# A change to a kernel

A Trainium2 kernel in raw Bass. Each change is traced through the code before it is run; then its result is given, and at the end why.

## The inputs

From the reference program:

~~~python
kernel_name = 'mk_cond_seq_d4_seqx_r8_7ae296'
~~~

The reference program's inputs, by name, type and shape:

~~~text
x: float32 [32, 128, 144]
cond_1152: float32 [32, 144]
L0_cond_g1: float32 [1]
L0_cond_g2: float32 [1]
L0_cond_qkv_w: float32 [432, 144]
L0_cond_qkv_b: float32 [432]
L0_cond_qg: float32 [1]
L0_cond_kg: float32 [1]
L0_cond_proj_w: float32 [144, 144]
L0_cond_proj_b: float32 [144]
L0_cond_fc1_w: float32 [576, 144]
L0_cond_fc1_b: float32 [576]
L0_cond_fc2_w: float32 [144, 576]
L0_cond_fc2_b: float32 [144]
L0_cond_ada_w: float32 [864, 144]
L0_cond_ada_b: float32 [864]
L1_cond_w_qkv: float32 [144, 432]
L1_cond_b_qkv: float32 [432]
L1_cond_w_proj: float32 [144, 144]
L1_cond_b_proj: float32 [144]
L1_cond_w_fc1: float32 [144, 576]
L1_cond_b_fc1: float32 [576]
L1_cond_w_fc2: float32 [576, 144]
L1_cond_b_fc2: float32 [144]
L1_cond_w_ada: float32 [144, 864]
L1_cond_b_ada: float32 [864]
L2_cond_qkv_w: float32 [144, 432]
L2_cond_qkv_b: float32 [432]
L2_cond_out_w: float32 [144, 144]
L2_cond_out_b: float32 [144]
L2_cond_w1: float32 [144, 576]
L2_cond_b1: float32 [576]
L2_cond_w2: float32 [576, 144]
L2_cond_b2: float32 [144]
L2_cond_ada_w: float32 [144, 864]
L2_cond_ada_b: float32 [864]
L3_cond_qkv_w: float32 [144, 432]
L3_cond_qkv_b: float32 [432]
L3_cond_proj_w: float32 [144, 144]
L3_cond_proj_b: float32 [144]
L3_cond_fc1_w: float32 [144, 576]
L3_cond_fc1_b: float32 [576]
L3_cond_fc2_w: float32 [576, 144]
L3_cond_fc2_b: float32 [144]
L3_cond_ada_w: float32 [144, 864]
L3_cond_ada_b: float32 [864]
~~~

## The kernel

This version passes the check below. Parts that the changes do not touch are left out, as marked.

~~~python
from contextlib import ExitStack
import concourse.bass as bass
from concourse import mybir
F32 = mybir.dt.float32
BF16 = mybir.dt.bfloat16
ALU = mybir.AluOpType
ACT = mybir.ActivationFunctionType
AX_X = mybir.AxisListType.X
LAYERS = 4
KINDS = "aaat"
SEQS, TOK, DIM = 32, 128, 144
HEADS = 16
HD = DIM // HEADS
HIDDEN = 4 * DIM
REM = DIM - 128
COPIES = 7
REM_ROWS = COPIES * REM
MID_ROW, LOW_ROW, BIAS_ROW = 64, 96, 48
GB = 4
GT = GB * TOK
GROUPS = SEQS // GB
QKM = 96
QKT = 2 * DIM // QKM
FCT = 5
FCM = [128, 128, 128, 128, 64]
# ... lines 26 to 28 left out
SCORE_ROWS = 120
MAX_ROW = 126
CH = 4
CHUNKS = HEADS // CH
STEPS = GB * CHUNKS
AHEAD = 3 * CHUNKS
# ... lines 35 to 52 stand in the diff
    flips = ["T1_0", "T1_1"] if nxt else []
    qk = ["QK0", "QK1", "QK2"] if nxt == "a" else []
    tok = ["Q0", "Q1", "Q2", "Q3"] if nxt == "t" else []
    vals = ["V0", "V1"] if nxt == "a" else []
    maxT = ["mT0", "mT1"] if nxt == "a" else []
# ... lines 58 to 68 stand in the diff
    same = [name for name in order[:order.index(use)] if LIN_BANK[name] == bank]
    if same:
# ... lines 71 to 75 left out
W_COLS = 3 * DIM + HIDDEN
ONES = 5 + 1
# ... lines 78 to 85 stand in the diff
    "v_done": 2, "v_ready": 2,
    "score_done": STEPS, "max_done": STEPS, "max_high": GB, "max_low": GB,
    "mT_done": GB, "mT_copied": GB,
# ... lines 89 to 95 stand in the diff
    "qk_rest": QKT, "qk_sq": QKT, "norm_done": 1, "norm_max": 1, "norm_ln": 1, "norm_exp": 1, "norm_y2": 1, "norm_t": 1,
    "norm_y": 1, "spread_done": QKT, "qk_scaled": QKT,
}
PER_GROUP_DMA = {"parts_stored": 3, "stack_loaded": 6, "m_loaded0": 2, "m_loaded1": 2, "m_loaded2": 2,
                 "m_loaded3": 2, "gates_loaded": 2,
# ... lines 101 to 106 stand in the diff
    def plus(self, n):
        return Group(self.base + n, self.reg)
# ... lines 109 to 118 left out
def blocks_kernel(nc, t, out):
    ctx = ExitStack()
    with ctx:
# ... lines 122 to 126 left out
        w_h = [sb(f"w_h{l}", [128, W_COLS]) for l in range(LAYERS)]
        w_h_rem = [sb(f"w_h_rem{l}", [128, W_COLS], BF16) for l in range(LAYERS)]
# ... lines 129 to 135 left out
        neg_half = sb("neg_half", [128, GB])
        stats = [sb(f"stats{i}", [128, GB, 6]) for i in range(2)]
        moments = [sb(f"moments{i}", [128, GB, 2]) for i in range(2)]
        mean_sq = sb("mean_sq", [128, 2, GB])
        var = [sb(f"var{i}", [128, GB]) for i in range(2)]
        rstd = [sb(f"rstd{i}", [128, GB]) for i in range(2)]
        normed = [sb(f"normed{i}", [128, GB, DIM]) for i in range(2)]
        normed_last = [sb(f"normed_last{i}", [128, GB, REM_ROWS]) for i in range(2)]
        mods = [sb(f"mods{i}", [128, 2, GB]) for i in range(2)]
        mods_rem = [sb(f"mods_rem{i}", [REM_ROWS, 2, GB]) for i in range(2)]
        hT = [sb(f"hT{i}", [128, GT]) for i in range(2)]
        hT_last = [sb(f"hT_last{i}", [REM_ROWS, GT]) for i in range(2)]
        hT_rem = [sb(f"hT_rem{i}", [128, GT], BF16) for i in range(2)]
        h_rest = sb("h_rest", [128, GT])
# ... lines 150 to 158 left out
        v_aug = v_room[:, :].rearrange("p (b h r) -> p b h r", b=GB, h=HEADS)
# ... lines 160 to 172 left out
        gelu = sb("gelu", [128, FCT, GT])
# ... lines 174 to 192 left out
        n1 = 2 * n0 + 4 * DIM
# ... lines 194 to 215 left out
        lin = [ps(f"lin{i}") for i in range(2)]
# ... lines 217 to 221 left out
        S = {name: ctx.enter_context(nc.semaphore(name)) for name in [*PER_GROUP, *PER_GROUP_DMA]}
# ... lines 223 to 226 left out
        def need(eng, name, group, k, ago=0):
            unit = 1 if name in PER_GROUP else 16
            if name in TOKEN_ONLY:
                group = group.plus(-FIRST_TOKEN_GROUP)
            n = PER_GROUP[name] if name in PER_GROUP else PER_GROUP_DMA[name]
            value = group.times(unit * n, unit * (n * (1 - ago) + k + 1))
            if group.reg is None and value <= 0:
                return
            eng.wait_ge(S[name], value)
# ... lines 236 to 238 left out
        def layers(eng, body):
            for l in range(LAYERS):
                with eng.Fori(0, GROUPS - 1) as g:
                    body(Group(l * GROUPS, g), l, l)
# ... lines 243 to 249 stand in the diff
            start_with(eng, PER_GROUP_DMA)
            eng.dma_start(cT[:, :], t["cT"][0:128, :]).then_inc(setup["c"], 16)
            eng.dma_start(cT_rem[0:REM, :], t["cT"][128:DIM, :]).then_inc(setup["c"], 16)
# ... lines 253 to 260 left out
            eng.wait_ge(setup["gates_kept"], LAYERS)
# ... lines 262 to 334 left out
        def _(eng):
# ... lines 336 to 360 left out
            def mods_of(J, l, i):
                need(eng, ("h1_ready_act", "h2_ready_act")[i], J, 3, ago=1)
                need(eng, ("h1_ready_dve", "h2_ready_dve")[i], J, 3, ago=1)
                at = J.in_layer(GB)
                name = ("mods1", "mods2")[i]
                eng.tensor_copy(mods[i][:, :, :], mod_main[:, l, 2 * i:2 * i + 2, bass.ds(at, GB)])\
# ... lines 367 to 376 stand in the diff
                    need(eng, "qk_mid", J, T)
                    if T == 0:
                        need(eng, "parts_stored", J, 2, ago=1)
                    eng.tensor_tensor(part_low[:, T, :], qk_rest[:, T, :], part_mid[:, T, :], ALU.subtract)\
                       .then_inc(S["qk_low"], 1)
# ... lines 382 to 399 left out
            def body(G, l, nxt):
# ... lines 401 to 403 left out
                if nxt is not None:
                    mods_of(G.plus(1), nxt, 0)
                    rstd_of(G.plus(1), 0)
                if KINDS[l] == "t":
# ... lines 408 to 416 stand in the diff
            start_with(eng, ("h1_ready_act", "h2_ready_act", "qk_high", "v_ready", "mT_copied", "exp_done",
                             "o_copied", "oT_ready", "gelu_ready", "tok_ready", "tok_exp", "qk_sq", "norm_ln", "norm_exp"))
# ... lines 419 to 424 left out
            for l in range(LAYERS):
                for r in (0, MID_ROW):
                    src = t[f"h_w{l}"][128:DIM, :].rearrange("(o r) n -> o r n", o=1).broadcast_to([3, REM, W_COLS])
                    eng.dma_start(w_stage[l][r:r + 3 * REM, :], src).then_inc(setup["staged"], 16)
# ... lines 429 to 434 left out
                eng.dma_start(w_f2[l][:, 0:4, :], t[f"f2_w{l}"][0:512, :].rearrange("(t p) n -> p t n", p=128))\
                   .then_inc(done, 16)
                eng.dma_start(w_f2[l][0:65, 4, :], t[f"f2_w{l}"][512:HIDDEN + 1, :]).then_inc(done, 16)
# ... lines 438 to 445 left out
            def modulated(J, i, kinds="aa"):
                need(eng, ("mods1", "mods2")[i], J, 1)
# ... lines 448 to 454 stand in the diff
                                   ACT.Identity, bias=mods_rem[i][:, 0, b:b + 1],
                                   scale=mods_rem[i][:, 1, b:b + 1])\
                       .then_inc(S[("h1_ready_act", "h2_ready_act")[i]], 1)
                for b in range(2):
                    eng.activation(hT[i][:, b * TOK:(b + 1) * TOK], bank[:, b * 256:b * 256 + TOK], ACT.Identity,
                                   bias=mods[i][:, 0, b:b + 1], scale=mods[i][:, 1, b:b + 1])\
                       .then_inc(S[("h1_ready_act", "h2_ready_act")[i]], 1)
            def squares(J, T):
                need(eng, "qk_taken", J, T)
                eng.activation(qk_sq[:, T, :], qk_raw[:, T, :], ACT.Square).then_inc(S["qk_sq"], 1)
# ... lines 465 to 470 left out
            def high(J, l, T):
                if T == 0:
                    need(eng, "parts_stored", J, 2, ago=1)
                if l == 0:
                    need(eng, "qk_scaled", J, T)
                    src = qk_fit[:, T, :]
                else:
# ... lines 478 to 492 stand in the diff
                eng.activation(max_T[:, b, :], lin_b[LIN_BANK[f"mT{b}"]][0:2 * HEADS, 0:TOK], ACT.Copy)\
                   .then_inc(S["mT_copied"], 1)
            def copy_o(G, b):
# ... lines 496 to 500 left out
                eng.activation(o_feat[:, b % 2, :], o_bank[b % 2][:, :], ACT.Copy).then_inc(S["o_copied"], 1)
# ... lines 502 to 520 left out
            first = Group(0)
            modulated(first, 0)
            for T in range(QKT):
                squares(first, T)
# ... lines 525 to 531 stand in the diff
                copy_max(G, 2)
                for i in range(STEPS):
                    need(eng, "st_done", G, i)
                    if i >= PBUFS:
                        need(eng, "pv_done", G, i - PBUFS)
                    else:
# ... lines 538 to 552 stand in the diff
                        copy_oT(G, (i - 10) // 4)
                copy_o(G, 3)
            def body(G, l, nxt):
                kinds = KINDS[l] + (KINDS[nxt] if nxt is not None else "-")
# ... lines 557 to 560 left out
                else:
# ... lines 562 to 564 left out
                    copy_oT(G, 1)
# ... lines 566 to 589 stand in the diff
                elif kinds[1] == "t":
# ... lines 591 to 594 left out
        def _(eng):
# ... lines 596 to 639 left out
            for l in range(LAYERS):
# ... lines 641 to 650 left out
                eng.tensor_tensor(w_rest, w_rest, w_parts[:, 1, :], ALU.subtract).then_inc(setup["split"], 1)
# ... lines 652 to 658 left out
            eng.wait_ge(setup["mods_done"], LAYERS + 1)
            eng.tensor_copy(mod_rem[:, :, :, :].rearrange("p l i b -> p (l i b)"), lin[0][0:REM_ROWS, :])\
               .then_inc(setup["mods_kept"], 1)
            eng.wait_ge(setup["split"], 7 * LAYERS)
            eng.memset(k_room[:, :].bitcast(BF16), -1.0).then_inc(setup["ones"], 1)
# ... lines 664 to 702 stand in the diff
                    else:
# ... lines 704 to 713 stand in the diff
                name, k = h_read_by(i, kinds)
                need(eng, name, J, k, ago=1)
                ready = S[("h1_ready_dve", "h2_ready_dve")[i]]
                bank = lin[LIN_BANK[("T1_1", "T2_1")[i]]]
                for b in range(2, 4):
                    c = (b - 2) * 256
                    eng.tensor_scalar(hT_last[i][:, b * TOK:(b + 1) * TOK], bank[0:REM_ROWS, c + TOK:c + 2 * TOK],
                                      mods_rem[i][:, 1, b:b + 1], mods_rem[i][:, 0, b:b + 1], ALU.mult, ALU.add)\
                       .then_inc(ready, 1)
                for b in range(2, 4):
                    c = (b - 2) * 256
# ... lines 725 to 744 stand in the diff
                    need(eng, "qk_scaled", J, QKT - 1, ago=1)
                    need(eng, "qk_sq", J, QKT - 1, ago=1)
                eng.tensor_copy(qk_raw[:, T, :], lin[LIN_BANK[f"QK{T}"]][0:QKM, :]).then_inc(S["qk_taken"], 1)
# ... lines 748 to 771 left out
            def mid(J, l, T):
                need(eng, "qk_high", J, T)
                if T == 0:
                    need(eng, "qk_low", J, QKT - 1, ago=1)
                if l == 0:
                    eng.tensor_tensor(qk_rest[:, T, :], qk_fit[:, T, :], part_high[:, T, :], ALU.subtract)\
                       .then_inc(S["qk_rest"], 1)
                else:
                    eng.tensor_tensor(qk_rest[:, T, :], lin[LIN_BANK[f"QK{T}"]][0:QKM, :],
                                      part_high[:, T, :], ALU.subtract).then_inc(S["qk_taken"], 1)
                need(eng, "qk_rest" if l == 0 else "qk_taken", J, T)
# ... lines 783 to 788 stand in the diff
                if c == 0:
# ... lines 790 to 800 left out
            def divide(G, b):
# ... lines 802 to 812 left out
                eng.tensor_tensor(o_tok[:, b % 2, :].rearrange("p (h d) -> p h d", d=HD), o[:, :, 0:HD],
                                  o_recip[:, b % 2, :].rearrange("p (h r) -> p h r", r=1)
                                  .broadcast_to([128, HEADS, HD]), ALU.mult).then_inc(S["o_normed"], 1)
            def residual(G, h, which):
                done, gated_name, x_name, use = (
# ... lines 818 to 821 left out
                if which == 0:
                    need(eng, "x_mlp", G, h, ago=1)
# ... lines 824 to 830 stand in the diff
                need(eng, gated_name, G, h)
                xs = x[:, bass.ds(G.in_layer(GB) + 2 * h, 2), :].rearrange("p b n -> p (b n)")
                eng.tensor_tensor(xs, xs, gated[:, h, :], ALU.add).then_inc(S[x_name], 1)
# ... lines 834 to 861 left out
            def token_values(J, b):
# ... lines 863 to 868 left out
                eng.tensor_reduce(tok_o[:, b % 2, :], tok_weighted[b % 2].rearrange("p (s k) -> p s k", k=HEADS),
                                  AX_X, ALU.add).then_inc(S["tok_values"], 1)
# ... lines 871 to 876 left out
                eng.tensor_tensor(tok_o[:, 2 + b % 2, :].rearrange("p (h d) -> p h d", d=HD),
                                  tok_o[:, b % 2, :].rearrange("p (h d) -> p h d", d=HD),
                                  tok_small[:, 4 + b % 2, :].rearrange("p (h o) -> p h o", o=1)
                                  .broadcast_to([128, HEADS, HD]), ALU.mult).then_inc(S["tok_normed"], 1)
            eng.wait_ge(setup["x"], 64)
            first = Group(0)
# ... lines 883 to 888 stand in the diff
            fit(first)
# ... lines 890 to 895 left out
            def body(G, l, nxt):
# ... lines 897 to 957 stand in the diff
        def _(eng):
# ... lines 959 to 961 left out
            def bank_of(use, J, this, nxt):
                before, turns = use_before(use, this, nxt)
                if before is not None:
                    _, name, k = LIN_USES[before]
                    need(eng, name, J, k, ago=(use in OF_NEXT) - (before in OF_NEXT) + turns)
                return lin[LIN_BANK[use]]
            eng.wait_ge(setup["silu"], 7)
            for l in range(LAYERS):
# ... lines 970 to 976 left out
                for w in range(2):
# ... lines 978 to 980 left out
                    ins = eng.matmul(o, silu_rem[:, :], w_ada_rem[l][:, c1:c1 + DIM], start=False, stop=True)
                ins.then_inc(setup["mods_done"], 1)
            eng.wait_ge(setup["mods_kept"], 2 * LAYERS)
            eng.matmul(lin[0][0:REM_ROWS, :], copier[:, :], mod_last[:, :, :, :].rearrange("p l i b -> p (l i b)"),
# ... lines 985 to 991 stand in the diff
                    eng.transpose(bank[:, b * 256:b * 256 + TOK], src[:, 0:128], ident[:, :])
                    ins = eng.transpose(bank[0:REM_ROWS, b * 256 + TOK:(b + 1) * 256],
                                        normed_last[i][:, 2 * h + b, :], ident[:, :])
                ins.then_inc(S[("t1_done", "t2_done")[i]], 1)
            def queries_keys(J, l, T, **turn):
                if T == 0:
                    need(eng, "h1_ready_act", J, 3)
                    need(eng, "h1_ready_dve", J, 3)
                bank = bank_of(f"QK{T}", J, **turn)[0:QKM, :]
                cols = slice(W_QK + T * QKM, W_QK + (T + 1) * QKM)
                eng.matmul(bank, w_h[l][:, cols], hT[0][:, :], start=True, stop=False)
                if T == 0:
                    need(eng, "h1_parts", J, 3)
                eng.matmul(bank, w_h_rem[l][:, cols], hT_rem[0][:, :], start=False, stop=True)\
                   .then_inc(S["qk_done"], 1)
# ... lines 1007 to 1020 left out
            def values(J, l, h, **turn):
                bank = bank_of(f"V{h}", J, **turn)
                for b in range(2):
                    tok = slice((2 * h + b) * TOK, (2 * h + b + 1) * TOK)
                    o = bank[:, b * DIM:(b + 1) * DIM]
                    cols = slice(W_V, W_V + DIM)
                    eng.matmul(o, hT[0][:, tok], w_h[l][:, cols], start=True, stop=False)
                    ins = eng.matmul(o, hT_rem[0][:, tok], w_h_rem[l][:, cols], start=False, stop=True)
                ins.then_inc(S["v_done"], 1)
# ... lines 1030 to 1043 left out
            def flip_max(J, b, **turn):
                need(eng, "max_low", J, b)
                bank_of(f"mT{b}", J, **turn)
                eng.transpose(lin_b[LIN_BANK[f"mT{b}"]][0:2 * HEADS, 0:TOK],
                              max_parts[:, b, :, :].rearrange("p i h -> p (i h)"), ident_b[:, :])\
                   .then_inc(S["mT_done"], 1)
# ... lines 1050 to 1083 left out
            def flip_o(G, b, **turn):
                if turn["this"] == "a":
                    need(eng, "o_normed", G, b)
                    src = o_tok[:, b % 2, :]
                else:
                    need(eng, f"mixed{b}", G, 0)
                    src = mixed[:, b, :]
                bank = bank_of(f"OD{b}", G, **turn)
                eng.transpose(bank[:, 0:TOK], src[:, 0:128], ident[:, :])
                eng.transpose(bank[0:REM, TOK:2 * TOK], src[:, 128:DIM], ident[:, :])\
                   .then_inc(S["o_flip_done"], 1)
# ... lines 1095 to 1105 left out
            def project(G, l, h, **turn):
                need(eng, "oT_ready", G, 2 * h + 1)
                bank = bank_of(f"PJ{h}", G, **turn)
                for b in range(2):
                    tok = slice((2 * h + b) * TOK, (2 * h + b + 1) * TOK)
                    o = bank[:, b * DIM:(b + 1) * DIM]
# ... lines 1112 to 1141 stand in the diff
            eng.wait_ge(setup["mods_kept"], 2 * LAYERS + 1)
            eng.wait_ge(setup["gates_kept"], LAYERS)
# ... lines 1144 to 1147 left out
            first = Group(0)
# ... lines 1149 to 1160 left out
            def body(G, l, nxt):
                J = G.plus(1)
                turn = dict(this=KINDS[l], nxt=None if nxt is None else KINDS[nxt])
                this, nxt_kind = turn["this"], turn["nxt"]
                if this == "a":
                    flip_max(G, 2, **turn)
                    for i in range(STEPS + LAG):
                        if i < STEPS:
                            shifted_scores(G, i)
                            if i + AHEAD < STEPS:
# ... lines 1171 to 1187 stand in the diff
                    o_to_tokens(G, 3)
                else:
                    flip_o(G, 0, **turn)
                    flip_o(G, 1, **turn)
# ... lines 1192 to 1204 stand in the diff
                elif nxt_kind == "t":
                    for b in range(GB):
# ... lines 1207 to 1229 stand in the diff
            layers(eng, body)
def kernel(**inputs):
# ... lines 1232 to 1256 left out
        qk, v = full["qkv"][:, :2 * DIM], full["qkv"][:, 2 * DIM:]
# ... lines 1258 to 1271 left out
~~~

## The check

Each version is built for the chip and then run in the instruction-level simulator with its race detector on. The run must end, and the outputs must be finite and agree with the reference within bounds. A version can fail by a data race, a semaphore race, a deadlock, NaN or inf, wrong values, a read of memory that it has not written, or a refusal by the build. The simulator fills memory that was never written with NaN and refuses most reads of bytes that still belong to an earlier tile.

## Change 1, to the kernel above

~~~diff
--- before.py
+++ after.py
@@ -35,18 +35,19 @@
 LAG = 2
 PBUFS = 4
 LIN_USES = {
-    "mT2": (0, "mT_copied", 2),
-    "T1_0": (1, "h1_ready_act", 3), "T1_1": (0, "h1_ready_dve", 3),
-    "mT3": (1, "mT_copied", 3),
-    "QK0": (0, "qk_taken", 0), "QK1": (1, "qk_taken", 1), "QK2": (1, "qk_taken", 2),
-    "OD0": (0, "oT_ready", 0), "OD1": (0, "oT_ready", 1), "OD2": (1, "oT_ready", 2), "OD3": (1, "oT_ready", 3),
+    "mT2": (0, "mT_copied", 2), "mT3": (1, "mT_copied", 3),
+    "T1_0": (0, "h1_ready_act", 3), "T1_1": (1, "h1_ready_dve", 3),
+    "QK0": (1, "qk_taken", 0), "QK1": (1, "qk_taken", 1), "QK2": (0, "qk_taken", 2),
+    "OD0": (0, "oT_ready", 0), "OD1": (1, "oT_ready", 1), "PJ0": (0, "proj_gated", 0),
+    "OD2": (1, "oT_ready", 2), "V0": (0, "v_ready", 0), "T2_0": (1, "h2_ready_act", 3),
+    "OD3": (0, "oT_ready", 3), "PJ1": (0, "proj_gated", 1), "V1": (1, "v_ready", 1),
     "Q0": (0, "tok_ready", 0), "Q1": (1, "tok_ready", 1), "Q2": (0, "tok_ready", 2), "Q3": (1, "tok_ready", 3),
-    "PJ0": (0, "proj_gated", 0), "V0": (0, "v_ready", 0), "PJ1": (1, "proj_gated", 1), "V1": (0, "v_ready", 1),
-    "T2_0": (1, "h2_ready_act", 3), "T2_1": (0, "h2_ready_dve", 3),
-    "F0": (1, "gelu_ready", 0), "F1": (0, "gelu_ready", 1), "F2": (1, "gelu_ready", 2),
-    "F3": (0, "gelu_ready", 3), "F4": (1, "gelu_ready", 4),
-    "M0": (0, "mlp_gated", 0), "mT0": (1, "mT_copied", 0), "M1": (1, "mlp_gated", 1), "mT1": (0, "mT_copied", 1),
+    "M0": (1, "mlp_gated", 0), "T2_1": (0, "h2_ready_dve", 3), "M1": (1, "mlp_gated", 1),
+    "mT0": (0, "mT_copied", 0), "mT1": (0, "mT_copied", 1),
 }
+for _h in range(2):
+    for _T in range(FCT):
+        LIN_USES[f"F{_h}{_T}"] = (_T % 2, "gelu_ready", _h * FCT + _T)
 LIN_BANK = {name: use[0] for name, use in LIN_USES.items()}
 OF_NEXT = {"T1_0", "T1_1", "QK0", "QK1", "QK2", "Q0", "Q1", "Q2", "Q3", "V0", "V1", "mT0", "mT1"}
 def uses_of(this, nxt):
@@ -58,11 +59,12 @@
     if this is None:
         return flips + qk + tok + vals + maxT
     if this == "a":
-        start = ["mT2"] + flips + ["mT3"] + qk[:2] + ["OD0"] + qk[2:] + ["OD1", "OD2", "PJ0", "OD3"]
+        start = ["mT2", "mT3"] + flips + qk[:1] + ["OD0"] + qk[1:] + ["OD1"]
     else:
-        start = ["OD0", "OD1"] + flips + ["OD2", "OD3", "PJ0"]
-    return (start + vals[:1] + ["PJ1"] + vals[1:] + tok + ["T2_0", "T2_1"]
-            + [f"F{T}" for T in range(FCT)] + ["M0"] + maxT[:1] + ["M1"] + maxT[1:])
+        start = ["OD0", "OD1"] + flips
+    hidden = [[f"F{h}{T}" for T in range(FCT)] for h in range(2)]
+    return (start + ["PJ0", "OD2"] + vals[:1] + ["T2_0", "OD3", "PJ1"] + vals[1:] + tok + hidden[0] + ["M0", "T2_1"]
+            + hidden[1] + ["M1"] + maxT)
 def use_before(use, this, nxt):
     order = uses_of(this, nxt)
     bank = LIN_BANK[use]
@@ -78,8 +80,8 @@
 CONSTS = 4 + 1 + QKM // HEADS + 2 + 1 + 1
 PER_GROUP = {
     "n1_stats": GB, "n1_aggr": GB, "n1_var": 3, "n1_rstd": 1, "n1_ready": GB + 1,
-    "n2_stats": GB, "n2_aggr": GB, "n2_var": 3, "n2_rstd": 1, "n2_ready": GB + 1,
-    "h1_parts": 4, "h2_parts": 4,
+    "n2_stats": GB, "n2_aggr": GB, "n2_var": 6, "n2_rstd": 2, "n2_ready": GB + 2,
+    "h1_parts": 4, "h2_parts": 8,
     "t1_done": 2, "t2_done": 2,
     "h1_ready_act": 4, "h1_ready_dve": 4, "h2_ready_act": 4, "h2_ready_dve": 4,
     "qk_done": QKT, "qk_taken": QKT, "qk_high": QKT, "qk_mid": QKT, "qk_low": QKT,
@@ -89,7 +91,7 @@
     "st_done": STEPS, "exp_done": STEPS, "pv_done": STEPS,
     "o_copied": GB, "o_tok_done": GB, "o_recip": GB, "o_normed": GB, "o_flip_done": GB, "oT_ready": GB,
     "proj_done": 2, "proj_gated": 2, "x_attn": 2,
-    "fc1_done": FCT, "gelu_ready": FCT, "fc2_done": 2, "mlp_gated": 2, "x_mlp": 2,
+    "fc1_done": 2 * FCT, "gelu_ready": 2 * FCT, "fc2_done": 2, "mlp_gated": 2, "x_mlp": 2,
     "mods1": 2, "mods2": 2,
     "tok_done": GB, "tok_ready": GB, "tok_prod": GB, "tok_scores": GB, "tok_max": GB, "tok_less": GB,
     "tok_exp": GB, "tok_sum": GB, "tok_recip": GB, "tok_weighted": GB, "tok_values": GB, "tok_normed": GB,
@@ -101,6 +103,18 @@
                  "mixed_stored": 4, "mixed0": 1, "mixed1": 1, "mixed2": 1, "mixed3": 1}
 TOKEN_ONLY = {name for name in [*PER_GROUP, *PER_GROUP_DMA] if name.startswith(("tok_", "mixed"))}
 FIRST_TOKEN_GROUP = KINDS.index("t") * GROUPS
+class Piece:
+    def __init__(self, i, h):
+        n = GB if i == 0 else GB // 2
+        self.seqs = range(h * n, (h + 1) * n)
+        self.here = slice(h * n, (h + 1) * n)
+        self.tokens = slice(h * n * TOK, (h + 1) * n * TOK)
+        self.last_seq = (h + 1) * n - 1
+        self.var = 3 * h
+        self.rstd = h
+        self.normed = h * (n + 1) + n - 1
+        self.ready = h * (n + 1) + n
+        self.parts = 4 * h
 class Group:
     def __init__(self, base, reg=None):
         self.base, self.reg = base, reg
@@ -243,7 +257,7 @@
                 body(Group(l * GROUPS + GROUPS - 1), l, l + 1 if l + 1 < LAYERS else None)
         def h_read_by(i, kinds):
             if i == 1:
-                return "fc1_done", FCT - 1
+                return "fc1_done", 2 * FCT - 1
             return ("v_done", 1) if kinds[0] == "a" else ("tok_done", GB - 1)
         @block.sync
         def _(eng):
@@ -367,10 +381,11 @@
                    .then_inc(S[name], 1)
                 eng.tensor_copy(mods_rem[i][:, :, :], mod_rem[:, l, 2 * i:2 * i + 2, bass.ds(at, GB)])\
                    .then_inc(S[name], 1)
-            def rstd_of(J, i):
-                need(eng, ("n1_var", "n2_var")[i], J, 2)
-                need(eng, ("n1_ready", "n2_ready")[i], J, GB - 1, ago=1)
-                eng.tensor_tensor(rstd[i][:, :], var[i][:, :], neg_half[:, :], ALU.pow)\
+            def rstd_of(J, i, h=0):
+                piece = Piece(i, h)
+                need(eng, ("n1_var", "n2_var")[i], J, piece.var + 2)
+                need(eng, ("n1_ready", "n2_ready")[i], J, piece.normed, ago=1)
+                eng.tensor_tensor(rstd[i][:, piece.here], var[i][:, piece.here], neg_half[:, piece.here], ALU.pow)\
                    .then_inc(S[("n1_rstd", "n2_rstd")[i]], 1)
             def lows(J):
                 for T in range(QKT):
@@ -408,9 +423,12 @@
                     weight(G, 2)
                     weight(G, 3)
                 mods_of(G, l, 1)
-                if nxt is not None and KINDS[nxt] == "a":
+                if nxt and KINDS[nxt] == "a":
                     lows(G.plus(1))
-                rstd_of(G, 1)
+                rstd_of(G, 1, 0)
+                rstd_of(G, 1, 1)
+                if nxt == 0:
+                    lows(G.plus(1))
             layers(eng, body)
         @block.scalar
         def _(eng):
@@ -448,7 +466,7 @@
                 need(eng, ("t1_done", "t2_done")[i], J, 0)
                 name, k = h_read_by(i, kinds)
                 need(eng, name, J, k, ago=1)
-                need(eng, ("h1_parts", "h2_parts")[i], J, 3, ago=1)
+                need(eng, ("h1_parts", "h2_parts")[i], J, (3, 7)[i], ago=1)
                 bank = lin[LIN_BANK[("T1_0", "T2_0")[i]]]
                 for b in range(2):
                     eng.activation(hT_last[i][:, b * TOK:(b + 1) * TOK], bank[0:REM_ROWS, b * 256 + TOK:(b + 1) * 256],
@@ -478,15 +496,14 @@
                     need(eng, "qk_done", J, T)
                     src = lin[LIN_BANK[f"QK{T}"]][0:QKM, :]
                 eng.activation(part_high[:, T, :], src, ACT.Copy).then_inc(S["qk_high"], 1)
-            def values(J):
-                for h in range(2):
-                    need(eng, "v_done", J, h)
-                    if h == 0:
-                        need(eng, "pv_done", J, STEPS - 1, ago=1)
-                    bank = lin[LIN_BANK[f"V{h}"]]
-                    eng.activation(v_aug[:, 2 * h:2 * h + 2, :, 0:HD],
-                                   bank[:, 0:2 * DIM].rearrange("p (b h d) -> p b h d", b=2, d=HD), ACT.Copy)\
-                       .then_inc(S["v_ready"], 1)
+            def values(J, h):
+                need(eng, "v_done", J, h)
+                if h == 0:
+                    need(eng, "pv_done", J, STEPS - 1, ago=1)
+                bank = lin[LIN_BANK[f"V{h}"]]
+                eng.activation(v_aug[:, 2 * h:2 * h + 2, :, 0:HD],
+                               bank[:, 0:2 * DIM].rearrange("p (b h d) -> p b h d", b=2, d=HD), ACT.Copy)\
+                   .then_inc(S["v_ready"], 1)
             def copy_max(J, b):
                 need(eng, "mT_done", J, b)
                 need(eng, f"m_loaded{b}", J, 1, ago=1)
@@ -525,7 +542,8 @@
             head_norms(first)
             for T in range(QKT):
                 high(first, 0, T)
-            values(first)
+            values(first, 0)
+            values(first, 1)
             copy_max(first, 0)
             copy_max(first, 1)
             def exponentials(G, nxt, kinds):
@@ -538,15 +556,15 @@
                         need(eng, "pv_done", G, i - PBUFS + STEPS, ago=1)
                     eng.activation(probs[:, i % PBUFS, :], st_bank[i % 2][:, :], ACT.Exp, scale=float(HD) ** -0.5)\
                        .then_inc(S["exp_done"], 1)
-                    if i == 4 and nxt is not None:
+                    if i == 5:
+                        copy_max(G, 3)
+                    if i == 7 and nxt is not None:
                         modulated(G.plus(1), 0, kinds)
-                    if i == 6:
-                        copy_max(G, 3)
-                    if i in (7, 9, 11) and kinds[1] == "a":
+                    if i in (9, 11, 13) and kinds[1] == "a":
                         if nxt == 0:
-                            squares(G.plus(1), (i - 7) // 2)
+                            squares(G.plus(1), (i - 9) // 2)
                         else:
-                            high(G.plus(1), nxt, (i - 7) // 2)
+                            high(G.plus(1), nxt, (i - 9) // 2)
                     if i >= 6 and i % 4 == 2:
                         copy_o(G, (i - 6) // 4)
                     if i >= 10 and i % 4 == 2:
@@ -566,24 +584,27 @@
                     if nxt is not None:
                         modulated(G.plus(1), 0, kinds)
                 copy_oT(G, 2)
+                if kinds[1] == "a":
+                    values(G.plus(1), 0)
+                modulated(G, 1)
                 copy_oT(G, 3)
                 if kinds[1] == "a":
-                    values(G.plus(1))
+                    values(G.plus(1), 1)
                     if nxt == 0:
                         for T in range(QKT):
                             high(G.plus(1), 0, T)
                 elif kinds[1] == "t":
                     for b in range(GB):
                         token_qkv(G.plus(1), b)
-                modulated(G, 1)
-                for T in range(FCT):
-                    need(eng, "fc1_done", G, T)
-                    if T == 0:
-                        need(eng, "fc2_done", G, 1, ago=1)
-                    m = FCM[T]
-                    eng.activation(gelu[0:m, T, :], lin[LIN_BANK[f"F{T}"]][0:m, :],
-                                   ACT.Gelu if l == LAYERS - 1 else ACT.Gelu_apprx_tanh)\
-                       .then_inc(S["gelu_ready"], 1)
+                for h in range(2):
+                    half = slice(h * GT // 2, (h + 1) * GT // 2)
+                    need(eng, "fc2_done", G, h, ago=1)
+                    for T in range(FCT):
+                        need(eng, "fc1_done", G, h * FCT + T)
+                        m = FCM[T]
+                        eng.activation(gelu[0:m, T, half], lin[LIN_BANK[f"F{h}{T}"]][0:m, 0:GT // 2],
+                                       ACT.Gelu if l == LAYERS - 1 else ACT.Gelu_apprx_tanh)\
+                           .then_inc(S["gelu_ready"], 1)
                 if kinds[1] == "a":
                     copy_max(G.plus(1), 0)
                     copy_max(G.plus(1), 1)
@@ -664,39 +685,40 @@
             eng.wait_ge(setup["mods_kept"], 2 * LAYERS + 1)
             def stand_alone(eng):
                 eng.sem_inc(setup["carrier"], 1)
-            def statistics(J, l, i):
-                pre = ("n1", "n2")[i]
+            def statistics(J, l, i, h=0):
+                pre, piece = ("n1", "n2")[i], Piece(i, h)
                 if i == 0:
                     need(eng, "x_mlp", J, 1, ago=2)
                 else:
-                    need(eng, "x_attn", J, 1)
-                need(eng, pre + "_ready", J, GB - 1, ago=1)
+                    need(eng, "x_attn", J, h)
+                need(eng, pre + "_ready", J, piece.normed, ago=1)
                 stand_alone(eng)
-                for b in range(GB):
+                for b in piece.seqs:
                     eng.bn_stats(stats[i][:, b, :], x[:, bass.ds(J.in_layer(GB) + b, 1), :].rearrange("p o d -> p (o d)"))\
                        .then_inc(S[pre + "_stats"], 1)
-                need(eng, pre + "_stats", J, GB - 1)
+                need(eng, pre + "_stats", J, piece.last_seq)
                 stand_alone(eng)
-                for b in range(GB):
+                for b in piece.seqs:
                     eng.bn_aggr(moments[i][:, b, :], stats[i][:, b, :]).then_inc(S[pre + "_aggr"], 1)
-                need(eng, pre + "_aggr", J, GB - 1)
+                need(eng, pre + "_aggr", J, piece.last_seq)
+                at = piece.here
                 if l == 0:
-                    eng.tensor_tensor(mean_sq[:, 0, :], moments[i][:, :, 0], moments[i][:, :, 0], ALU.mult)\
+                    eng.tensor_tensor(mean_sq[:, 0, at], moments[i][:, at, 0], moments[i][:, at, 0], ALU.mult)\
                        .then_inc(S[pre + "_var"], 1)
-                    need(eng, pre + "_var", J, 0)
-                    eng.tensor_tensor(mean_sq[:, 1, :], mean_sq[:, 0, :], moments[i][:, :, 1], ALU.add)\
+                    need(eng, pre + "_var", J, piece.var)
+                    eng.tensor_tensor(mean_sq[:, 1, at], mean_sq[:, 0, at], moments[i][:, at, 1], ALU.add)\
                        .then_inc(S[pre + "_var"], 1)
-                    need(eng, pre + "_var", J, 1)
-                    eng.tensor_scalar(var[i][:, :], mean_sq[:, 1, :], float(DIM), 1e-24, ALU.mult, ALU.max)\
+                    need(eng, pre + "_var", J, piece.var + 1)
+                    eng.tensor_scalar(var[i][:, at], mean_sq[:, 1, at], float(DIM), 1e-24, ALU.mult, ALU.max)\
                        .then_inc(S[pre + "_var"], 1)
                 else:
-                    eng.tensor_scalar(var[i][:, :], moments[i][:, :, 1], 1e-6, None, ALU.add)\
+                    eng.tensor_scalar(var[i][:, at], moments[i][:, at, 1], 1e-6, None, ALU.add)\
                        .then_inc(S[pre + "_var"], 3)
-            def normalise(J, l, i):
-                pre = ("n1", "n2")[i]
-                need(eng, pre + "_rstd", J, 0)
-                need(eng, ("t1_done", "t2_done")[i], J, 1, ago=1)
-                for b in range(GB):
+            def normalise(J, l, i, h=0):
+                pre, piece = ("n1", "n2")[i], Piece(i, h)
+                need(eng, pre + "_rstd", J, piece.rstd)
+                need(eng, ("t1_done", "t2_done")[i], J, 1 if i == 0 else h, ago=1)
+                for b in piece.seqs:
                     src = x[:, bass.ds(J.in_layer(GB) + b, 1), :].rearrange("p o d -> p (o d)")
                     if l == 0:
                         ins = eng.tensor_scalar(normed[i][:, b, :], src, rstd[i][:, b:b + 1], None, ALU.mult)
@@ -704,10 +726,11 @@
                         ins = eng.tensor_scalar(normed[i][:, b, :], src, moments[i][:, b, 0:1], rstd[i][:, b:b + 1],
                                                 ALU.subtract, ALU.mult)
                     ins.then_inc(S[pre + "_ready"], 1)
-                need(eng, pre + "_ready", J, GB - 1)
-                eng.tensor_copy(normed_last[i][:, :, :].rearrange("p b (o n) -> p b o n", n=REM),
-                                normed[i][:, :, 128:DIM].rearrange("p b (o n) -> p b o n", o=1)
-                                .broadcast_to([128, GB, COPIES, REM])).then_inc(S[pre + "_ready"], 1)
+                need(eng, pre + "_ready", J, piece.normed)
+                n = len(piece.seqs)
+                eng.tensor_copy(normed_last[i][:, piece.here, :].rearrange("p b (o n) -> p b o n", n=REM),
+                                normed[i][:, piece.here, 128:DIM].rearrange("p b (o n) -> p b o n", o=1)
+                                .broadcast_to([128, n, COPIES, REM])).then_inc(S[pre + "_ready"], 1)
             def modulated(J, i, kinds="aa"):
                 need(eng, ("mods1", "mods2")[i], J, 1)
                 need(eng, ("t1_done", "t2_done")[i], J, 1)
@@ -725,20 +748,29 @@
                     eng.tensor_scalar(hT[i][:, b * TOK:(b + 1) * TOK], bank[:, c:c + TOK],
                                       mods[i][:, 1, b:b + 1], mods[i][:, 0, b:b + 1], ALU.mult, ALU.add)\
                        .then_inc(ready, 1)
-                done, other = ("h1_parts", "h2_parts")[i], ("h2_parts", "h1_parts")[i]
-                need(eng, ("h1_ready_act", "h2_ready_act")[i], J, 1)
-                need(eng, ("h1_ready_dve", "h2_ready_dve")[i], J, 1)
-                eng.tensor_copy(hT_rem[i][0:BIAS_ROW, :], hT_last[i][0:BIAS_ROW, :])
-                eng.tensor_copy(hT_rem[i][MID_ROW:REM_ROWS, :], hT_last[i][MID_ROW:REM_ROWS, :]).then_inc(S[done], 1)
-                need(eng, done, J, 0)
-                need(eng, other, J, 3, ago=2 if i == 0 else 0)
-                eng.tensor_tensor(h_rest[MID_ROW:REM_ROWS, :], hT_last[i][MID_ROW:REM_ROWS, :],
-                                  hT_rem[i][MID_ROW:REM_ROWS, :], ALU.subtract).then_inc(S[done], 1)
-                need(eng, done, J, 1)
-                eng.tensor_copy(hT_rem[i][MID_ROW:REM_ROWS, :], h_rest[MID_ROW:REM_ROWS, :]).then_inc(S[done], 1)
-                need(eng, done, J, 2)
-                eng.tensor_tensor(hT_rem[i][LOW_ROW:REM_ROWS, :], h_rest[LOW_ROW:REM_ROWS, :],
-                                  hT_rem[i][LOW_ROW:REM_ROWS, :], ALU.subtract).then_inc(S[done], 1)
+            def last_parts(J, i, h=0):
+                done, other, piece = ("h1_parts", "h2_parts")[i], ("h2_parts", "h1_parts")[i], Piece(i, h)
+                k, tok = piece.parts, piece.tokens
+                if i == 0 or h == 0:
+                    need(eng, ("h1_ready_act", "h2_ready_act")[i], J, 1)
+                if i == 0 or h == 1:
+                    need(eng, ("h1_ready_dve", "h2_ready_dve")[i], J, 1)
+                if i == 1 and h == 0:
+                    need(eng, "fc1_done", J, 2 * FCT - 1, ago=1)
+                eng.tensor_copy(hT_rem[i][0:BIAS_ROW, tok], hT_last[i][0:BIAS_ROW, tok])
+                eng.tensor_copy(hT_rem[i][MID_ROW:REM_ROWS, tok], hT_last[i][MID_ROW:REM_ROWS, tok])\
+                   .then_inc(S[done], 1)
+                need(eng, done, J, k)
+                if h == 0:
+                    need(eng, other, J, (7, 3)[i], ago=2 if i == 0 else 0)
+                eng.tensor_tensor(h_rest[MID_ROW:REM_ROWS, tok], hT_last[i][MID_ROW:REM_ROWS, tok],
+                                  hT_rem[i][MID_ROW:REM_ROWS, tok], ALU.subtract).then_inc(S[done], 1)
+                need(eng, done, J, k + 1)
+                eng.tensor_copy(hT_rem[i][MID_ROW:REM_ROWS, tok], h_rest[MID_ROW:REM_ROWS, tok])\
+                   .then_inc(S[done], 1)
+                need(eng, done, J, k + 2)
+                eng.tensor_tensor(hT_rem[i][LOW_ROW:REM_ROWS, tok], h_rest[LOW_ROW:REM_ROWS, tok],
+                                  hT_rem[i][LOW_ROW:REM_ROWS, tok], ALU.subtract).then_inc(S[done], 1)
             def raw(J, T):
                 need(eng, "qk_done", J, T)
                 if T == 0:
@@ -783,6 +815,11 @@
                 if T == 0:
                     need(eng, "parts_stored", J, 2, ago=1)
                 eng.tensor_copy(part_mid[:, T, :], qk_rest[:, T, :]).then_inc(S["qk_mid"], 1)
+            def mid_or_raw(J, l, T):
+                if l == 0:
+                    raw(J, T)
+                else:
+                    mid(J, l, T)
             def maximum(J, i):
                 b, c = divmod(i, CHUNKS)
                 need(eng, "score_done", J, i)
@@ -824,7 +861,7 @@
                     need(eng, "n1_ready", G, GB - 1)
                 else:
                     need(eng, "x_attn", G, h)
-                    need(eng, "n2_ready", G, GB - 1)
+                    need(eng, "n2_ready", G, Piece(1, h).normed)
                 eng.tensor_tensor(gated[:, h, :], lin[LIN_BANK[f"{use}{h}"]][:, 0:2 * DIM],
                                   gates[:, which, 2 * h:2 * h + 2, :].rearrange("p b n -> p (b n)"), ALU.mult)\
                    .then_inc(S[gated_name], 1)
@@ -883,6 +920,7 @@
             statistics(first, 0, 0)
             normalise(first, 0, 0)
             modulated(first, 0)
+            last_parts(first, 0)
             for T in range(QKT):
                 raw(first, T)
             head_norms(first)
@@ -897,61 +935,64 @@
                 J = G.plus(1)
                 kinds = KINDS[l] + (KINDS[nxt] if nxt is not None else "-")
                 if kinds[0] == "a":
-                    if nxt is not None:
-                        statistics(J, nxt, 0)
                     for i in range(AHEAD, STEPS):
                         maximum(G, i)
                     split_max(G, GB - 1)
                     if nxt is not None:
+                        statistics(J, nxt, 0)
                         normalise(J, nxt, 0)
                         modulated(J, 0, kinds)
-                    for T in range(QKT):
-                        if kinds[1] == "a":
-                            if nxt == 0:
-                                raw(J, T)
-                            else:
-                                mid(J, nxt, T)
-                        if T == 0:
-                            divide(G, 0)
+                        last_parts(J, 0)
+                    take = mid_or_raw if kinds[1] == "a" else None
+                    divide(G, 0)
+                    if take:
+                        take(J, nxt, 0)
+                        take(J, nxt, 1)
                     divide(G, 1)
+                    if take:
+                        take(J, nxt, 2)
+                    residual(G, 0, 0)
+                    statistics(G, l, 1, 0)
                     divide(G, 2)
+                    normalise(G, l, 1, 0)
                     divide(G, 3)
                     if nxt == 0:
                         head_norms(J)
                 else:
                     token_values(G, 0)
                     token_scores(G, 2)
-                    if nxt is not None:
-                        statistics(J, nxt, 0)
                     token_values(G, 1)
                     token_scores(G, 3)
                     if nxt is not None:
+                        statistics(J, nxt, 0)
                         normalise(J, nxt, 0)
                     token_values(G, 2)
                     if nxt is not None:
                         modulated(J, 0, kinds)
+                        last_parts(J, 0)
+                    residual(G, 0, 0)
+                    statistics(G, l, 1, 0)
                     token_values(G, 3)
-                residual(G, 0, 0)
+                    normalise(G, l, 1, 0)
+                last_parts(G, 1, 0)
                 residual(G, 1, 0)
-                statistics(G, l, 1)
+                statistics(G, l, 1, 1)
                 if nxt == 0:
                     fit(J)
                     for T in range(QKT):
                         mid(J, 0, T)
-                normalise(G, l, 1)
+                normalise(G, l, 1, 1)
+                residual(G, 0, 1)
                 modulated(G, 1)
+                last_parts(G, 1, 1)
                 if kinds[1] == "a":
                     for i in range(AHEAD):
                         maximum(J, i)
                         if i % CHUNKS == CHUNKS - 1:
                             split_max(J, i // CHUNKS)
-                        if i == 2 * CHUNKS - 1:
-                            residual(G, 0, 1)
                 elif kinds[1] == "t":
                     token_scores(J, 0)
                     token_scores(J, 1)
-                if kinds[1] != "a":
-                    residual(G, 0, 1)
                 residual(G, 1, 1)
             layers(eng, body)
         @block.tensor
@@ -985,7 +1026,7 @@
                        start=True, stop=True).then_inc(setup["mods_done"], 1)
             def flip_rows(J, i, h, **turn):
                 use = ("T1_", "T2_")[i] + str(h)
-                need(eng, ("n1_ready", "n2_ready")[i], J, GB)
+                need(eng, ("n1_ready", "n2_ready")[i], J, Piece(i, 0 if i == 0 else h).ready)
                 bank = bank_of(use, J, **turn)
                 for b in (0, 1):
                     src = normed[i][:, 2 * h + b, :]
@@ -1112,30 +1153,35 @@
                     eng.matmul(o, oT[:, tok], w_o[l][:, :], start=True, stop=False)
                     ins = eng.matmul(o, oT_rem[:, tok], w_o_rem[l][:, :], start=False, stop=True)
                 ins.then_inc(S["proj_done"], 1)
-            def up(G, l, T, **turn):
-                def piece(T, w, h, **flags):
+            def up(G, l, h, **turn):
+                tok = slice(h * GT // 2, (h + 1) * GT // 2)
+                def product(T, w, act, **flags):
                     cols = slice(W_F1 + T * 128, W_F1 + T * 128 + FCM[T])
-                    return eng.matmul(lin[LIN_BANK[f"F{T}"]][0:FCM[T], :], w[:, cols], h, **flags)
-                if T == 0:
-                    need(eng, "h2_ready_act", G, 3)
-                    need(eng, "h2_ready_dve", G, 3)
-                if T != 1:
-                    bank_of(f"F{T}", G, **turn)
-                    piece(T, w_h[l], hT[1][:, :], start=True, stop=False)
-                if T == 0:
-                    bank_of("F1", G, **turn)
-                    piece(1, w_h[l], hT[1][:, :], start=True, stop=False)
-                    need(eng, "h2_parts", G, 3)
-                piece(T, w_h_rem[l], hT_rem[1][:, :], start=False, stop=True).then_inc(S["fc1_done"], 1)
-            def down(G, l, bank, b):
-                o = bank[:, (b % 2) * DIM:(b % 2 + 1) * DIM]
+                    return eng.matmul(lin[LIN_BANK[f"F{h}{T}"]][0:FCM[T], 0:GT // 2], w[:, cols], act[:, tok], **flags)
+                need(eng, ("h2_ready_act", "h2_ready_dve")[h], G, 3)
                 for T in range(FCT):
-                    if b == 0:
-                        need(eng, "gelu_ready", G, T)
+                    if T != 1:
+                        bank_of(f"F{h}{T}", G, **turn)
+                        product(T, w_h[l], hT[1], start=True, stop=False)
+                    if T == 0:
+                        bank_of(f"F{h}1", G, **turn)
+                        product(1, w_h[l], hT[1], start=True, stop=False)
+                        need(eng, "h2_parts", G, Piece(1, h).parts + 3)
+                    product(T, w_h_rem[l], hT_rem[1], start=False, stop=True).then_inc(S["fc1_done"], 1)
+                    yield T
+            def down(G, l, b, **turn):
+                h = b // 2
+                if b % 2 == 0:
+                    bank_of(f"M{h}", G, **turn)
+                o = lin[LIN_BANK[f"M{h}"]][:, (b % 2) * DIM:(b % 2 + 1) * DIM]
+                for T in range(FCT):
+                    if b % 2 == 0:
+                        need(eng, "gelu_ready", G, h * FCT + T)
                     k = 128 if T < FCT - 1 else FCM[T] + 1
                     ins = eng.matmul(o, gelu[0:k, T, b * TOK:(b + 1) * TOK], w_f2[l][0:k, T, :], start=T == 0,
                                      stop=T == FCT - 1)
-                return ins
+                if b % 2:
+                    ins.then_inc(S["fc2_done"], 1)
             eng.wait_ge(setup["weights_first"], 16 * 5)
             eng.wait_ge(setup["split"], 7 * LAYERS)
             eng.wait_ge(setup["clear"], 1)
@@ -1171,17 +1217,19 @@
                                 scores(G, i + AHEAD)
                         if i >= LAG:
                             weighted_values(G, i - LAG)
-                        if i == 3 and nxt is not None:
+                        if i == 4:
+                            flip_max(G, 3, **turn)
+                        if i == 6 and nxt is not None:
                             flip_rows(J, 0, 0, **turn)
                             flip_rows(J, 0, 1, **turn)
-                        if i == 5:
-                            flip_max(G, 3, **turn)
-                        if i in (6, 8, 10) and nxt_kind == "a":
-                            queries_keys(J, nxt, (i - 6) // 2, **turn)
+                        if i in (8, 10, 12) and nxt_kind == "a":
+                            queries_keys(J, nxt, (i - 8) // 2, **turn)
                         if i in (7, 11, 15):
                             o_to_tokens(G, i // 4 - 1)
                         if i in (9, 13):
                             flip_o(G, i // 4 - 2, **turn)
+                        if i == 15:
+                            project(G, l, 0, **turn)
                     if nxt == 0:
                         head_norms(J)
                     flip_o(G, 2, **turn)
@@ -1192,13 +1240,12 @@
                     if nxt is not None:
                         flip_rows(J, 0, 0, **turn)
                         flip_rows(J, 0, 1, **turn)
+                    project(G, l, 0, **turn)
                     flip_o(G, 2, **turn)
-                    flip_o(G, 3, **turn)
-                project(G, l, 0, **turn)
-                if this == "a":
-                    flip_o(G, 3, **turn)
                 if nxt_kind == "a":
                     values(J, nxt, 0, **turn)
+                flip_rows(G, 1, 0, **turn)
+                flip_o(G, 3, **turn)
                 project(G, l, 1, **turn)
                 if nxt_kind == "a":
                     values(J, nxt, 1, **turn)
@@ -1207,23 +1254,26 @@
                         token_qkv(J, nxt, b, **turn)
                 if nxt == 0:
                     spread_norms(J)
-                flip_rows(G, 1, 0, **turn)
+                for T in up(G, l, 0, **turn):
+                    pass
+                down(G, l, 0, **turn)
+                down(G, l, 1, **turn)
                 flip_rows(G, 1, 1, **turn)
-                for T in range(FCT):
-                    up(G, l, T, **turn)
-                    if T > 0 and nxt_kind == "a":
-                        scores(J, T - 1)
-                for h in range(2):
-                    bank = bank_of(f"M{h}", G, **turn)
-                    for b in (2 * h, 2 * h + 1):
-                        if nxt_kind == "a":
-                            scores(J, CHUNKS + 2 * b)
-                        ins = down(G, l, bank, b)
-                        if nxt_kind == "a":
-                            scores(J, CHUNKS + 2 * b + 1)
-                            if b == 0:
-                                flip_max(J, 0, **turn)
-                    ins.then_inc(S["fc2_done"], 1)
+                ahead = iter(range(AHEAD))
+                def some_scores(n):
+                    if nxt_kind == "a":
+                        for _ in range(n):
+                            scores(J, next(ahead))
+                for T in up(G, l, 1, **turn):
+                    some_scores(1)
+                some_scores(1)
+                down(G, l, 2, **turn)
+                some_scores(2)
+                if nxt_kind == "a":
+                    flip_max(J, 0, **turn)
+                some_scores(1)
+                down(G, l, 3, **turn)
+                some_scores(3)
                 if nxt_kind == "a":
                     flip_max(J, 1, **turn)
             eng.wait_ge(setup["weights"], 16 * 5 * (LAYERS - 1))
~~~

### Trace

1. Hunks in order.
- LIN_USES: new banks; F becomes F00..F14. uses_of: new order.
- PER_GROUP: n2_var 6, n2_rstd 2, n2_ready 6, h2_parts 8, fc1_done and gelu_ready 10.
- Piece is new; h_read_by(1) gives index 9.
- Pool: rstd_of by halves; `lows` placed by nxt.
- ACT: h2_parts index 7, `values` per half, copy_max(3) at i=5, modulated at 7, high/squares at 9, 11, 13, gelu by halves.
- DVE: statistics, normalise and last_parts by halves; residuals moved.
- PE: flips, QK, PJ0, `up`, `down` and scores rescheduled.

2. Piece arithmetic. Piece(0,0): n=4, normed 3, ready 4, parts 0. Piece(1,0): normed 1, ready 2, var 0. Piece(1,1): normed 4, ready 5, var 3, parts 4. n2_ready receives 2+1+2+1=6. n2_var receives 3+3, n2_rstd 1+1, h2_parts 4+4. All match the new constants. n2_stats and n2_aggr wait for last_seq 1 and 3, so they stay at 4.

3. Does PE issue order equal uses_of for a→a? PE: mT2, mT3 (i=4), T1_0 and T1_1 (6), QK0 (8), OD0 (9), QK1 (10), QK2 (12), OD1 (13), PJ0 (15), OD2, V0, T2_0, OD3, PJ1, V1, F00..F04, M0, T2_1, F10..F14, M1/mT0, mT1. M1 opens in down(2) before flip_max(0), as listed. `up` opens bank F01 right after F00, also as listed. t→t gives OD0, OD1, T1_0, T1_1, PJ0, OD2, T2_0, OD3, PJ1, Q0..Q3, F; this agrees as well.

4. Bank waits, a→a. Bank 0: T1_0 after mT_copied 2, OD0 after h1_ready_act 3, QK2 after oT_ready 0, PJ0 after qk_taken 2, V0 after proj_gated 0, OD3 after v_ready 0, PJ1 after oT_ready 3, F00 after proj_gated 1, T2_1 after gelu_ready 4, F10 after h2_ready_dve 3. Bank 1: T1_1 after mT_copied 3, QK0 after h1_ready_dve 3, OD1 after qk_taken 1, OD2 after oT_ready 1, T2_0 after oT_ready 2, V1 after h2_ready_act 3, F01 after v_ready 1, M0 after gelu_ready 3, F11 after mlp_gated 0. Each is the last reader of that use, so two engines never share a bank. The body of use_before for the wrap is partly left out; mT2 and mT3 rest on it.

5. Can the exponentials loop deadlock? PE i=6 needs n1_ready; DVE reaches it after maximum(15), whose scores PE issued at i=3. ACT does copy_max(3) at 5 (mT_done from PE i=4) and modulated at 7. PE i=8 then gets h1 data and h1_parts 3. PE i=9 OD0 needs divide(0), whose input came from o_to_tokens(0) at i=7 and ACT copy_o(0) at 6. ACT high(0) at 9 needs qk_done 0 from PE i=8. PE i=10 needs qk_taken 0, from DVE after high(0). PE i=12 needs oT_ready 0, from ACT i=10. PE i=13 needs divide(1) and qk_taken 1; ACT high(1) at 11 feeds it. PE i=15 needs oT_ready 1 (ACT 14) and qk_taken 2 (high(2) at ACT 13). No cycle.

6. DVE tail. residual(G,0,0) needs proj_done 0, issued at PE i=15 before anything that waits on divide(2). normalise(G,1,0) needs Pool rstd; Pool's earlier `lows` for nxt≥1 needs qk_mid 0..2, which DVE issued before that residual. For nxt=0, `lows` follows both rstd calls, so mid(J,0), which DVE issues before normalise(G,1,1), holds up no rstd. ACT high(J,0) needs fit, which needs spread_norms, issued before `up`. Open.

7. PE second half. flip_rows(G,1,0) needs n2_ready index 2; ACT modulated(G,1) reads it; last_parts(G,1,0) needs only h2_ready_act 1. up(0) needs h2_parts 3, then gelu 0..4, down 0 and 1, fc2_done 0. DVE residual(G,0,1) waits for that fc2_done before modulated; PE's flip_rows(G,1,1) does not wait for that residual. up(1) waits h2_ready_dve 3 and h2_parts 7. Scores: 5+1+2+1+3=12=AHEAD, with 8 issued before flip_max(J,0), which needs four. The iterator never runs out.

8. Is h_rest overwritten too early? last_parts(G,1,0) waits for h1_parts of G, while the latest reader is last_parts(G+1,0). Before writing h_rest it also executes `need(eng, done, J, k)` on its own later DVE copy. VectorE is strict FIFO by the Trainium skill's PSUM page, and the kernel already uses one increment for two copies here. That wait covers the older reader. For h=1 the columns are 256..511 and the same wait stands.

9. Other reuse. hT_rem[1] waits fc1_done 9 of the previous group. hT_last[1] on ACT waits h2_parts 7; on DVE it waits fc1_done 9, whose matmuls waited for h2_parts 7. normed[1] halves wait t2_done h. gelu halves wait fc2_done h, and down reads only the matching b*TOK columns. gated and x: residual(·,1) waits n2_ready 1 or 4, that half's last normalise. v_aug waits pv_done 15.

10. Accumulation. M halves finish b even before b odd starts its columns in the bank, so cleared bits hurt nothing. F outputs are 256 of 512 columns. Row 64 of gelu tile 4 is not written by m=64, so the ones row survives.

11. Token bodies. statistics(J) is now after token_values(1), and Pool's rstd_of(J,0) precedes weight 2 and 3; token_values(2) comes after statistics, so this holds provided weights 0 and 1 are issued earlier (left-out lines). residual(G,0,0) before token_values(3) needs mixed0 and mixed1; the old modulated(J,0), through T1 after OD1, also stood before token_values(3) and needed both. The sync queue's position of gates_loaded is left out.

12. Prelude: bank order T1_0, T1_1, QK0, QK1, QK2, V0, V1, mT0, mT1; each wait has a reader already issued by DVE or ACT. last_parts(first,0) is called there.

13. No failure is found. The riskiest access is the early last_parts(G,1,0) on h_rest and hT_rem[1], closed by `need(eng, done, J, k)` and the fc1_done wait. What remains is a deadlock through unseen sync-queue order. The forecast is that it passes.

Verdict before the run: it passes the check (chance of passing: 80 in 100).

### Result

The version passed the check.

## Why change 1 passed

A near version deadlocked:

~~~text
DeadlockException: Deadlock detected!
simulate(): machine quiescent with 10 timeline(s) still parked — deadlock:
  Core 0: DVE waits for PL, PL waits for DVE.
  The program has branches, so an instruction said to be still to come may never run.
  Core 0: DVE is stuck at I-2999 (EventSemaphore, just before kernel.py:722): n2_rstd (Sem108) is 2 and must be >= 3. PL I-668 (TensorTensor, kernel.py:388) would add 1, but comes 7 instructions after I-8732, where PL is stuck; 15 more instructions would add to it.
[cut]
~~~

From that version to this one:

~~~diff
--- before.py
+++ after.py
@@ -424,8 +424,10 @@
                     weight(G, 3)
                 mods_of(G, l, 1)
-                if nxt is not None and KINDS[nxt] == "a":
+                if nxt and KINDS[nxt] == "a":
                     lows(G.plus(1))
                 rstd_of(G, 1, 0)
                 rstd_of(G, 1, 1)
+                if nxt == 0:
+                    lows(G.plus(1))
             layers(eng, body)
         @block.scalar
~~~

The tightest place is Pool's turn between `lows` and `rstd_of` while `nxt == 0`. DVE runs `normalise(G, l, 1, 0)` first, and only later `fit(J)` and `mid(J, 0, T)`. That normalise waits for `need(eng, pre + "_rstd", J, piece.rstd)`, and `lows(J)` waits for `need(eng, "qk_mid", J, T)`. Pool must therefore issue `rstd_of(G, 1, 0)` before `lows`. The lines `if nxt and KINDS[nxt] == "a":` and, after both rstd calls, `if nxt == 0:` give that order.

The near version's `nxt is not None` also admits 0, so `lows` came first. DVE waited for n2_rstd and Pool, likely in `lows` on qk_mid, waited for DVE. The message prints n2_rstd as 2, needing 3. `need` computes `n * (1 - ago) + k + 1`, which is 2 + 0 + 1 = 3 for Group 0, so this is likely the first group's first half. The 2 would then be a start credit from a left-out part of `start_with`.

For `nxt` of 1 or 2, the early `lows` is safe: `take(J, nxt, 0)` to `take(J, nxt, 2)` issue every mid before `residual(G, 0, 0)` and the normalise. The rule is that engine streams run in order and a wait cannot pass if its increment lies behind it in a cycle. It comes from the code, and the message confirms the DVE and Pool cycle.

On a chip. No chip run of this version is shown, and a pass in the simulator leaves that open.

The trace in hindsight. Step 6 decided it: it placed `lows` after both rstd calls for `nxt` 0, and before them where DVE issues the mids early. It did not say that the opposite order closes a cycle with `normalise(G, l, 1, 0)`, and step 13 ranked a buffer reuse above it.

Step 7 is false in "last_parts(G,1,0) needs only h2_ready_act 1": it also waits for fc1_done index 9 one group ago, h1_parts index 3 and its own h2_parts.

Step 4's wrap of mT2 and mT3, step 11's placing of the weights and gates, and step 12's tensor prelude rested on left-out lines. The pass settles these and the open doubt about fit and sync-queue order for the simulator only.

To carry over. When a wait is split into halves and its first half moves ahead of other work on one engine, check that the engine supplying it issues that half before any wait on the work now behind it, separately for each layer case such as `nxt` 0, where the first index is falsy.
